# DRAM layout and DMA access patterns of the second layer's staging tensors (x1 residual, transposed x1 tiles) and of the local-index broadcast load

A Trainium2 kernel in raw Bass, reviewed for correctness before it was run.

## The reference

~~~python
import numpy as np
import jax
import jax.numpy as jnp
def _softmax(x, axis=-1):
    return jax.nn.softmax(x, axis=axis)
def _gelu(x):
    return jax.nn.gelu(x, approximate=True)
def _silu(x):
    return jax.nn.silu(x)
def _sigmoid(x):
    return jax.nn.sigmoid(x)
def _layernorm(x, axis=-1, eps=1e-05):
    m = jnp.mean(x, axis=axis, keepdims=True)
    v = jnp.var(x, axis=axis, keepdims=True)
    return (x - m) / jnp.sqrt(v + eps)
def _scatter_add(tgt, idx, src, axis=0):
    return tgt.at[idx].add(src)
def _segment_sum(src, seg, n):
    return jax.ops.segment_sum(src, seg, n)
kernel_name = 'mk_gnn_resnorm_d2_gnn_r8_fe4812'
def setup_inputs(seed: int=0):
    np.random.seed(seed)
    _w = jnp.asarray
    def _rec_inputs():
        import jax
        import jax.numpy as jnp
        _gk = jax.random.key(seed)
        x = -0.0002117 + 1 * jax.random.normal(jax.random.fold_in(_gk, 1), (12500, 256), jnp.float32)
        src = jax.random.randint(jax.random.fold_in(_gk, 2), (200000,), 0, 12500, jnp.int32)
        dst = jax.random.randint(jax.random.fold_in(_gk, 3), (200000,), 0, 12500, jnp.int32)
        _o = jnp.argsort(dst, stable=True)
        src = src[_o]
        dst = dst[_o]
        edge_weight = jax.random.uniform(jax.random.fold_in(_gk, 13), (200000,), jnp.float32, 0.0, 1)
        return (x, src, dst, edge_weight)
    x, src, dst, edge_weight = _rec_inputs()
    def _L0_gnn_setup():
        import jax, jax.numpy as jnp
        import numpy as np
        N = 12500
        E = 200000
        DIN = 256
        DOUT = 128
        H = 4
        DH = DOUT // H
        ORDER = 1
        EPS = 1e-09
        NEG_SLOPE = 0.2
        def _leaky(x):
            return jnp.where(x >= 0, x, NEG_SLOPE * x)
        key = jax.random.key(seed)
        ks = jax.random.split(key, 8)
        feat_in = jax.random.normal(ks[0], (N, DIN), jnp.float32)
        row = jax.random.randint(ks[1], (E,), 0, N)
        col = jax.random.randint(ks[2], (E,), 0, N)
        adj_vals = jax.random.uniform(ks[3], (E,), jnp.float32)
        W = jax.random.normal(ks[4], (ORDER + 1, H, DIN, DH), jnp.float32) * 0.05
        b = jnp.zeros((ORDER + 1, H, DH), jnp.float32)
        att = jax.random.normal(ks[5], (ORDER, H, 2 * DH), jnp.float32) * 0.05
        scale = jnp.ones((ORDER + 1, H, DH), jnp.float32)
        offset = jnp.zeros((ORDER + 1, H, DH), jnp.float32)
        return {'feat_in': feat_in, 'row': row, 'col': col, 'adj_vals': adj_vals, 'W': W, 'b': b, 'att': att, 'scale': scale, 'offset': offset}
    _L0_gnn_all = _L0_gnn_setup()
    _L0_gnn_in = {k: v for k, v in _L0_gnn_all.items() if k in ('W', 'b', 'att', 'scale', 'offset')}
    del _L0_gnn_all
    def _L1_gnn_setup():
        import jax, jax.numpy as jnp
        import numpy as np
        N_NODES = 1250
        N_EDGES = 40000
        IN_DIM = 256
        OUT_DIM = 256
        LN_EPS = 1e-05
        key = jax.random.key(seed)
        ks = jax.random.split(key, 4)
        x = jax.random.normal(ks[0], (N_NODES, IN_DIM), dtype=jnp.float32)
        edge_index = jax.random.randint(ks[1], (2, N_EDGES), 0, N_NODES, dtype=jnp.int64)
        W_msg = jax.random.normal(ks[2], (2 * IN_DIM, OUT_DIM), dtype=jnp.float32) / np.sqrt(2 * IN_DIM)
        b_msg = jnp.zeros((OUT_DIM,), dtype=jnp.float32)
        W_upd = jax.random.normal(ks[3], (IN_DIM + OUT_DIM, OUT_DIM), dtype=jnp.float32) / np.sqrt(IN_DIM + OUT_DIM)
        b_upd = jnp.zeros((OUT_DIM,), dtype=jnp.float32)
        gamma = jnp.ones((OUT_DIM,), dtype=jnp.float32)
        beta = jnp.zeros((OUT_DIM,), dtype=jnp.float32)
        return {'x': x, 'edge_index': edge_index, 'W_msg': W_msg, 'b_msg': b_msg, 'W_upd': W_upd, 'b_upd': b_upd, 'gamma': gamma, 'beta': beta}
    _L1_gnn_all = _L1_gnn_setup()
    _L1_gnn_in = {k: v for k, v in _L1_gnn_all.items() if k in ('W_msg', 'b_msg', 'W_upd', 'b_upd', 'gamma', 'beta')}
    del _L1_gnn_all
    return {'x': x, 'src': src, 'dst': dst, 'edge_weight': edge_weight, 'L0_gnn_W': _L0_gnn_in['W'], 'L0_gnn_b': _L0_gnn_in['b'], 'L0_gnn_att': _L0_gnn_in['att'], 'L0_gnn_scale': _L0_gnn_in['scale'], 'L0_gnn_offset': _L0_gnn_in['offset'], 'L1_gnn_W_msg': _L1_gnn_in['W_msg'], 'L1_gnn_b_msg': _L1_gnn_in['b_msg'], 'L1_gnn_W_upd': _L1_gnn_in['W_upd'], 'L1_gnn_b_upd': _L1_gnn_in['b_upd'], 'L1_gnn_gamma': _L1_gnn_in['gamma'], 'L1_gnn_beta': _L1_gnn_in['beta']}
def reference(x, src, dst, edge_weight, L0_gnn_W, L0_gnn_b, L0_gnn_att, L0_gnn_scale, L0_gnn_offset, L1_gnn_W_msg, L1_gnn_b_msg, L1_gnn_W_upd, L1_gnn_b_upd, L1_gnn_gamma, L1_gnn_beta):
    import jax
    import jax.numpy as jnp
    def _L0_gnn_ref(feat_in, row, col, adj_vals, W, b, att, scale, offset):
        import jax, jax.numpy as jnp
        import numpy as np
        N = 12500
        E = 200000
        DIN = 256
        DOUT = 128
        H = 4
        DH = DOUT // H
        ORDER = 1
        EPS = 1e-09
        NEG_SLOPE = 0.2
        def _leaky(x):
            return jnp.where(x >= 0, x, NEG_SLOPE * x)
        feat = jax.nn.relu(jnp.einsum('nd,ohdk->ohnk', feat_in, W) + b[:, :, None, :])
        feat_self = feat[0]
        feat_nei = feat[1]
        a_self, a_neigh = (att[0, :, :DH], att[0, :, DH:])
        att_s = _leaky(jnp.einsum('hnk,hk->hn', feat_self, a_self))
        att_n = _leaky(jnp.einsum('hnk,hk->hn', feat_nei, a_neigh))
        edge_w = (att_s[:, row] + att_n[:, col]) * adj_vals
        msgs = edge_w[..., None] * feat_nei[:, col, :]
        agg = jax.vmap(lambda m: jax.ops.segment_sum(m, row, num_segments=N))(msgs)
        feat = jnp.stack([feat_self, agg], axis=0)
        mean = feat.mean(axis=-1, keepdims=True)
        var = feat.var(axis=-1, keepdims=True) + EPS
        feat = (feat - mean) * scale[:, :, None, :] * jax.lax.rsqrt(var) + offset[:, :, None, :]
        per_order = feat.transpose(0, 2, 1, 3).reshape(ORDER + 1, N, H * DH)
        feat_out = jnp.concatenate([per_order[o] for o in range(ORDER + 1)], axis=1)
        return feat_out
    def _L1_gnn_ref(x, edge_index, W_msg, b_msg, W_upd, b_upd, gamma, beta):
        import jax, jax.numpy as jnp
        import numpy as np
        N_NODES = 1250
        N_EDGES = 40000
        IN_DIM = 256
        OUT_DIM = 256
        LN_EPS = 1e-05
        row, col = (edge_index[0], edge_index[1])
        msg_in = jnp.concatenate([x[row], x[col]], axis=-1)
        messages = jax.nn.relu(msg_in @ W_msg + b_msg)
        aggregated = jax.ops.segment_sum(messages, col, num_segments=x.shape[0])
        h = jax.nn.relu(jnp.concatenate([x, aggregated], axis=-1) @ W_upd + b_upd)
        mu = jnp.mean(h, axis=-1, keepdims=True)
        var = jnp.mean(jnp.square(h - mu), axis=-1, keepdims=True)
        return (h - mu) * jax.lax.rsqrt(var + LN_EPS) * gamma + beta
    edge_index = jnp.stack([src, dst])
    x = _layernorm(x + _L0_gnn_ref(x, src, dst, edge_weight, L0_gnn_W, L0_gnn_b, L0_gnn_att, L0_gnn_scale, L0_gnn_offset), axis=-1)
    x = _layernorm(x + _L1_gnn_ref(x, edge_index, L1_gnn_W_msg, L1_gnn_b_msg, L1_gnn_W_upd, L1_gnn_b_upd, L1_gnn_gamma, L1_gnn_beta), axis=-1)
    return x
_drawn_inputs = setup_inputs
def setup_inputs(seed=0):
    import zlib
    import numpy as np
    out = dict(_drawn_inputs(seed))
    spreads = {'L0_gnn_b': (0.0, 0.1),
     'L0_gnn_scale': (1.0, 0.2),
     'L0_gnn_offset': (0.0, 0.1),
     'L1_gnn_b_msg': (0.0, 0.1),
     'L1_gnn_b_upd': (0.0, 0.511),
     'L1_gnn_gamma': (1.0, 0.2),
     'L1_gnn_beta': (0.0, 0.1)}
    factors = {}
    for name, (base, spread) in spreads.items():
        noise = np.random.default_rng([zlib.crc32(name.encode()), seed]).standard_normal(out[name].shape)
        drawn = base * np.exp(spread * noise) if base else spread * noise
        out[name] = jnp.asarray(drawn.astype(out[name].dtype))
    for name, factor in factors.items():
        out[name] = (out[name] * factor).astype(out[name].dtype)
    return out
~~~

## The kernel before

This version passed the check below.

Parts that the change does not touch are left out, as marked.

~~~python
import concourse.bass as bass
from concourse import mybir
from contextlib import ExitStack
f32 = mybir.dt.float32
i32 = mybir.dt.int32
bf16 = mybir.dt.bfloat16
f16 = mybir.dt.float16
ALU = mybir.AluOpType
ACT = mybir.ActivationFunctionType
AX = mybir.AxisListType
N = 12500
E = 200000
NT = 98
NP = 49
LASTR = N - 97 * 128
NROW = NT * 128
CH = 1563
CROWS = 1664
NS = 1664
NGT = NS // 4
NG = 403
NC = 13
NH = 7
BL = 3
NB = 108
LANES = 116
COLS = 16
BE = LANES * COLS
NBC = NB * COLS
PC = 15
SLOT = 128 * PC
FW = 132
RW = FW + 2
PIECE = 5
NQ = 4
NPIECE = NQ * 128
MROWS = 210560
NGA = NT * NQ
NPART = 6
SH = COLS - 1 + COLS
LS = 125
LOOK = 3
DEEP = 10
EVS = ((0, 3), (3, 6), (6, 9), (9, 12), (12, 15))
NE = len(EVS)
HALVES = ((0, 9), (9, PC))
C_ID, C_IO, C_LT, C_PID, C_STEP, C_DUMP, C_LIM = 0, 128, 256, 384, 385, 398, 400
C_RK = C_LIM + NB
C_M1 = C_RK + 1
CW = C_M1 + 1
M16, M1, M64 = 201326592.0, 12582912.0, 805306368.0
AW = 12160
A_M = 3
A_ROW = A_M + 2
A_CNT = A_ROW + 4
A_FLAG = A_CNT + 2
A_TILE = A_FLAG + 8 + 14 + 2 + 4 + 1
A_CHUNK = A_TILE + 4
A_LOC = A_CHUNK + 15 + 1
P_TILE, P_NODE, P_DST = 11, 12, 16
S_PREP = P_DST + 1
B_DONE = 4
LAG = 2
I_NP = 3
I_NPT = I_NP + 1
I_PRE = I_NPT + 4
I_D = I_PRE + 2
I_DONE = I_D + 5
T_FLAG = 9
T_DONE = T_FLAG + 1
U_KEYS = {"u0": 4, "u1": 3}
U_EDGE = {"u0": 13, "u1": 12}
U_ROOT = 2 + 16
U_NORM = 7 + U_ROOT
U_X1 = 11 + U_ROOT + U_NORM
U_MID = U_X1 + 2
U_FIN = 5 + 2 * U_NORM
FIRSTS = [(2, c0, min(c0 + 4, NC)) for c0 in range(0, NC, 4)]
TABS = [(kind, c0, min(c0 + 4, NC)) for kind in range(2) for c0 in range(0, NC, 4)]
SHARED = {"b_" + n: ("s_" + m, NB) for n, m in (("hs", "oh"), ("me", "pr"), ("mm", "rk"), ("rc", "L"), ("rv", "F"), ("s2", "lb"), ("sc", "eq"),
# ... lines 81 to 93 left out
SHARED.update({"b_tr": ("a_mm", NP), "b_xt": ("a_hi", NP), "b_x": ("a_lo", NP), "b_xb": ("a_r", NP), "b_pq": ("a_m", NP)})
SHARED.update({"g_qm": ("s_tr", 4 * NB), "g_qc": ("s_sel", 4 * NB), "g_xq": ("tab", 16 * 8)})
def wait(e, sem, v):
    if isinstance(v, int):
# ... lines 98 to 114 left out
HEAD = 5
LAST_ROW = [min(33 * (p + 1) + HEAD, 4 * NG) for p in range(NP)]
FIRST_B = [8 * p + 12 for p in range(NP)]
B_STEPS = 22
E_END = FIRST_B[NP - 1] + B_STEPS
FIRST_F = [-(-n // 4) + 3 for n in LAST_ROW]
F_STEPS = 18
F_END = FIRST_F[NP - 1] + F_STEPS
def placed(first, steps, hurry):
    at = {}
    for p in range(NP):
        start, per = hurry.get(p, (steps, 1))
        for o in range(steps):
            g = first[p] + (o if o < start else start + (o - start) // per)
            at.setdefault(g, []).append((p, o))
    return at
AT_B = placed(FIRST_B, B_STEPS, {NP - 5: (14, 2), NP - 4: (8, 2), NP - 3: (0, 2), NP - 2: (0, 3)})
QL = 4
SPAN = 11
AT_F = placed(FIRST_F, F_STEPS, {NP - 4: (8, 2), NP - 3: (0, 2), NP - 2: (0, 3)})
def pq(p, n):
    return p + min(p, QL) + n
def ahead(j):
    return max(0, min(NP, int((4 * j + 3 + SPAN) / 16.5) // 2 + 1) - QL)
def dense(g, at):
    return at.get(g, ())
def sorting(body):
    for j in range(NB + DEEP):
        body(j)
def need(b):
    return min(NP - 1, (b + 1) // 2)
def uses(i, g, d, u):
    return i + ((g - d) // u + 1)
def gate(e, s):
    e.sem_inc(s, 1)
def known(j, *conditions):
    return isinstance(j, int) and any(f(j) for f in conditions)
def gnn(nc, x, xT, src, dst, ew, srcB, dstB, ewB, dst0, W0, b0, att, scale, offset, Wm, bm, Wu, bu, gam, bet, cst, out):
    ctx = ExitStack()
    with ctx:
        def sb(name, shape, dt=f32):
            return ctx.enter_context(nc.sbuf_tensor(name, shape, dt))
        sems = {}
        def S(name):
            name = SHARED[name][0] if name in SHARED else name
            if name not in sems:
                sems[name] = ctx.enter_context(nc.semaphore("q_" + name))
            return sems[name]
        def base(name):
            return SHARED[name][1] if name in SHARED else 0
        def waitn(e, name, v):
            if not isinstance(v, int) or v > 0:
                e.wait_ge(S(name), v + base(name))
        def dram(name, shape, dt=f32):
            return nc.dram_tensor(name, shape, dt).ap()
        srcT = dram("d_src", (CROWS, 128), i32)
        dstT = dram("d_dst", (CROWS, 128), i32)
        d_tile = dram("d_tile", (NC, 128), i32)
        d_t = dram("d_t", (NROW, FW))
        d_ts = dram("d_ts", (NROW, 3 * FW), bf16)
        d_m = dram("d_m", (MROWS * RW,))
        rows_m = d_m.rearrange("(a b) -> a b", b=RW)
        runs_m = d_m.rearrange("(a b c) -> a b c", b=PIECE, c=RW)
        zero_m = d_m[NB * SLOT * RW:MROWS * RW].rearrange("(a b) -> a b", b=256)
        acc0 = dram("d_acc0", (NROW + 128, 256))
        acc1 = dram("d_acc1", (NROW + 128, 256))
        d_b = dram("d_b", (3, 768), bf16)
        d_xp = dram("d_xp", (NROW, 256))
        d_x1 = dram("d_x1", (NROW, 256))
        d_p = dram("d_p", (NROW, 256))
        d_q = dram("d_q", (NROW, 256))
        d_y = dram("d_y", (NP * 128, 512))
        d_loc = dram("d_loc", (NS, 128), bf16)
        srcF, dstF = (t.rearrange("a b -> (a b)").rearrange("(a b c) -> a b c", b=128, c=1) for t in (srcT, dstT))
        big = sb("big", [128, NT + 1, 256])
        tabs = sb("tabs", [128, 3 * NGT * 4])
        scr = sb("scr", [128, 5008])
        has = sb("has", [128, NT])
        c = sb("cstb", [128, CW])
        ats = sb("ats", [128, NT, 4])
        trow = sb("trow", [NC, 128], i32)
        zer = sb("zer", [128, 256])
        flg = sb("flg", [128, 1], i32)
        ident = c[:, C_ID:C_ID + 128]
        iota = c[:, C_IO:C_IO + 128]
        ltri = c[:, C_LT:C_LT + 128]
        ones = sb("ones", [128, 128])
        onesb = sb("onesb", [3, 128], bf16)
        b3 = sb("b3", [3, 3, 256], bf16)
        w0 = sb("w0", [128, 2, 256])
        attb = sb("attb", [128, 256])
        scb = sb("scb", [128, 256])
        ofb = sb("ofb", [128, 256])
        A = sb("arena", [128, AW])
        small = sb("small", [128, 4, 112])
        wm = sb("wm", [128, 2, 512])
        wut = sb("wut", [128, 2, 256])
        bbt = sb("bbt", [128, 256])
        def carve(buf, start=0):
            at = [start]
            def take(*shape):
                n = 1
                for s in shape:
                    n *= s
                v = buf[:, at[0]:at[0] + n]
                at[0] += n
                assert at[0] <= buf.shape[1], at[0]
                if len(shape) == 1:
                    return v
                names = "abcd"[:len(shape)]
                return v.rearrange(f"p ({' '.join(names)}) -> p {' '.join(names)}",
                                   **{k: s for k, s in zip(names, shape)})
            return take
        PS = [ctx.enter_context(nc.psum_tensor(f"ps{i}", [128, 512], f32)) for i in range(8)]
        s_const, s_w, s_pad, s_tab, s_dl = (S(n) for n in ("const", "w", "pad", "tab", "dl"))
        s_A = S("A")
        s_Ap, s_At, s_tl = (S(n) for n in ("Ap", "At", "tl"))
        s_gate = {q.engine: S(f"gate{n}") for n, q in enumerate((nc.gpsimd, nc.vector, nc.scalar, nc.sync))}
        def go(e):
            gate(e, s_gate[e.engine])
        def q4(ap):
            return ap.rearrange("p (a b) -> p a b", a=4)
        def q2(ap):
            return ap.rearrange("p (a b) -> p a b", a=2)
        def b16(v):
            return v.bitcast(bf16)
        def h16(v):
            return v.bitcast(f16)
        def grid(v, n):
            return v.rearrange("p (a b) -> p a b", b=n)
        tabN, tabS, tabK = (grid(tabs[:, k * NGT * 4:(k + 1) * NGT * 4], 4) for k in range(3))
        tabS = tabS.bitcast(i32)
        take = carve(scr[:, :])
        bia = take(32)[0:24, :]
        brem = take(32)[0:24, :]
# ... lines 250 to 263 left out
        LB = [h16(take(NT // 2)) for _ in range(2)]
        LB2 = [h16(take(NT // 2)) for _ in range(2)]
        TOTS = [h16(take(64)) for _ in range(2)]
        EQ = [grid(h16(take(COLS * (COLS - 1) // 2)), COLS - 1) for _ in range(4)]
        RKP, U2 = (take(COLS) for _ in range(2))
        QD, CD = (grid(b16(take(COLS)), 2) for _ in range(2))
        DD = [grid(b16(take(COLS)), 2) for _ in range(2)]
        TMP = take(COLS)
        CNT = take(NB)
# ... lines 273 to 279 left out
        OHR = [b16(take(COLS * 64)).rearrange("p (c n) -> p c n", n=128) for _ in range(2)]
        VAL = [b16(take(COLS * NPART * COLS // 2)).rearrange("p (c n) -> p c n", n=NPART * COLS) for _ in range(2)]
        OHD = [b16(take(PC * 64)).rearrange("p (c n) -> p c n", n=128)]
        OHC = grid(b16(take(COLS * COLS // 2)), COLS)
        take = carve(flat, 256)
        vt = take(1600)
        NPA, NPC, NPQ, SI = (take(NB) for _ in range(4))
        NPT, DB, HU = (take(NT) for _ in range(3))
        kb, chk = (take(1) for _ in range(2))
        take = carve(tabs[:, :])
        OHS = [grid(h16(take(NT * COLS // 2)), NT) for _ in range(3)]
        PR = [grid(h16(take(NT * COLS // 2)), NT) for _ in range(2)]
        OHD.append(b16(take(PC * 64)).rearrange("p (c n) -> p c n", n=128))
        take = carve(scr[:, :])
        SELT = [b16(take(COLS * 64)).rearrange("p (c n) -> p c n", n=128) for _ in range(2)]
        SPL = [b16(take(3 * FW)).rearrange("p (b n) -> p b n", b=2) for _ in range(3)]
        RS = take(2, FW)
# ... lines 297 to 304 left out
        MK = h16(take(NPIECE // 2))
# ... lines 306 to 319 left out
        WI = take(NB).bitcast(i32)
# ... lines 321 to 325 left out
        TS = [take(2, FW) for _ in range(4)]
        UN = take(2, 128)
        FWN = [b16(take(3 * FW // 2)) for _ in range(2)]
        raw = take(3 * NBC)
        srB, dsB = (raw[:, k * NBC:(k + 1) * NBC].bitcast(i32) for k in range(2))
        wB = raw[:, 2 * NBC:3 * NBC]
        OHS.append(grid(h16(take(NT * COLS // 2)), NT))
        PT = [take(NPART - 1, COLS) for _ in range(4)]
        MSG = [raw[:, k * PC * RW:(k + 1) * PC * RW].rearrange("p (c w) -> p c w", w=RW) for k in range(2)]
        take = carve(A)
        XT0B = [take(2, 256) for _ in range(3)]
        X0 = [take(2, 256) for _ in range(2)]
        GB = [take(PIECE, RW) for _ in range(4)]
        US = take(2, 128)
        SQ0 = take(2, 128)
        SW = [take(PIECE, 256) for _ in range(2)]
        take(8320 - 8312)
        X1 = [take(2, 256) for _ in range(2)]
        XN = take(2, 256)
        XT1 = take(4, 128)
        PB = take(2, 256)
        YB, VV, XC1, SQ1, Z1 = (take(2, 128) for _ in range(5))
        def FS(j):
            return q2(PS[1 + j % 2][:, 0:256])
        def SD(j):
            return PS[1 + j % 2][:, 256:264]
        def so(g, a, n):
            return PS[0][:, 128 + 80 * (g % 4) + a:128 + 80 * (g % 4) + a + n]
        take = carve(A)
        G1 = [take(4, 256) for _ in range(8)]
        OH1 = [take(4, 128) for _ in range(4)]
        LBC = [b16(take(BL * 256)) for _ in range(2)]
        take = carve(scr[:, 0:4096])
        OT1 = [take(4, 128) for _ in range(2)]
        UH = [take(2, 256) for _ in range(3)]
        AT = take(4, 128)
        XTL = [take(4, 128) for _ in range(2)]
        take = carve(scr[:, 0:4096])
        SW.append(take(PIECE, 256))
        OHW = [take(PIECE, 128) for _ in range(3)]
        IT = [take(128) for _ in range(3)]
        TI = take(NT, NQ).bitcast(i32)
        XR = scr[:, 4096:4608].rearrange("p (a b) -> p a b", a=2)
        XTQ = q4(w0[:, :, :].rearrange("p a b -> p (a b)"))
        def turn(H, ring):
            return ring[H % len(ring)]
        QB = PS[0:3]
        AB = PS[3:7]
        PG = PS[7]
        WU = q4(wm[:, :, :].rearrange("p a b -> p (a b)"))
        WUB = wm[:, :, 0:256]
        GM, BB = attb[:, :], scb[:, :]
        take = carve(big[:, :, :].rearrange("p a b -> p (a b)"))
        uS = take(1600).bitcast(i32)
        uD = take(1600).bitcast(i32)
        uW = take(1600)
        ukf, uct, ufl, udk, uwc = (take(1) for _ in range(5))
        uki, uk2, uix = (take(1).bitcast(i32) for _ in range(3))
        uG, uQ, uM, uO = (take(256) for _ in range(4))
        uE, uL = take(128), take(128)
        vA, vX, vN, vT, vC, vS, vH = (take(256) for _ in range(7))
        vY, vV = take(128), take(128)
        vPQ = take(512)
        v1, v2, v3, v4, v5 = (take(4) for _ in range(5))
        v6 = take(4).bitcast(i32)
        def pair(t, j):
            return t[bass.ds(j * 256, 256), :].rearrange("(b p) c -> p b c", p=128)
        def sm(g, a, n):
            return small[:, g % 4, a:a + n]
        def sb2(p, a, n):
            return small[:, 2 + p % 2, a:a + n]
        def bc2(ap):
            return ap.unsqueeze(1).to_broadcast([128, 2, ap.shape[1]])
        hb = [128, 2, 4, 32]
        def h4(ap):
            return ap.rearrange("p b (h d) -> p b h d", h=4)
        def bh(ap):
            return ap.rearrange("p (b h) -> p b h", b=2)
        def four(rows, j):
            return rows[j // 32:j // 32 + 1, j % 32 * 4:j % 32 * 4 + 4]
        def done(j, last, lag=0):
            return isinstance(j, int) and not 0 <= j - lag < last
        def AC(p):
            return q2(PS[4 + p % 2][:, :])
        block = ctx.enter_context(nc.Block())
        def stored_own(e):
            for g in range(2):
                e.wait_ge(S(f"d_st{g}"), 16 * (25 - g))
        def stored_m(e):
            for g in range(2):
                for h in range(2):
                    e.wait_ge(S(f"s_st{g}{h}"), 16 * (NB // 2))
        def stored_p(e):
            e.wait_ge(S("b_s3"), 16 * NP)
        def stored_b(e):
            stored_own(e)
            stored_p(e)
            e.wait_ge(S("b_s1"), 16 * NP)
            e.wait_ge(S("b_s4"), 16 * NP)
        def finished(e):
            for g in range(3):
                e.wait_ge(S(f"g_st{g}"), 16 * (18 if g == 0 else 16))
        def unsorted(e, name, body):
            r = e.alloc_register(name)
            e.load([r], flg[0:1, 0:1])
            with e.If_ne(r, 0):
                body()
        @block.sync
        def _(e):
            e.dma_start(c[:, :], cst).then_inc(s_const, 16)
            def rows_in(t, s, n, sem):
                e.dma_start(t[0:112, :], s[0:112, :]).then_inc(sem, 16)
                e.dma_start(t[112:n, :], s[112:n, :]).then_inc(sem, 16)
            for n, b in enumerate((b0.rearrange("(a o) h d -> a (o h d)", a=1), bm.rearrange("(a n) -> a n", a=1),
                                   bu.rearrange("(a n) -> a n", a=1))):
                e.dma_start(bia[8 * n:8 * n + 8, :], b.rearrange("a (p c) -> (a p) c", p=8)).then_inc(S("s_br"), 16)
            rows_in(dst_i, dst.rearrange("(p c) -> p c", p=125), 125, S("s_dst"))
            rows_in(srB, srcB, LANES, S("s_in"))
            rows_in(wB, ewB, LANES, S("s_inw"))
            rows_in(dsB, dstB, LANES, S("s_ind"))
            e.dma_start(dbi, dst0.rearrange("(a b) -> a b", a=1).to_broadcast([128, NB])).then_inc(S("s_ind"), 16)
            for k in range(2):
                for o in range(2):
                    e.dma_start(w0[:, k, o * 128:(o + 1) * 128].rearrange("p (h d) -> p h d", h=4),
                                W0[o, :, k * 128:(k + 1) * 128, :].rearrange("h p d -> p h d")).then_inc(S("w0"), 16)
            for o in range(2):
                e.dma_start(attb[:, o * 128:(o + 1) * 128].rearrange("p (h d) -> p h d", h=4),
                            att[0:1, :, o * 32:(o + 1) * 32].to_broadcast([128, 4, 32])).then_inc(s_w, 16)
            e.dma_start(scb[:, :], scale.rearrange("(a o) h d -> a (o h d)", a=1).to_broadcast([128, 256])).then_inc(s_w, 16)
            e.dma_start(ofb[:, :], offset.rearrange("(a o) h d -> a (o h d)", a=1).to_broadcast([128, 256])).then_inc(s_w, 16)
            def loadt(p, buf, j, g):
# ... lines 457 to 484 left out
            e.wait_ge(S("s_bd"), 16)
            e.dma_start(b3[:, :, :], d_b.rearrange("k (n m) -> k n m", n=3)).then_inc(S("s_bd"), 16)
            def sort(j):
                if j == 8:
                    e.wait_ge(s_A, A_TILE)
                    e.dma_start(d_tile.rearrange("c p -> p c"), tI, allow_slow_non_contiguous=True).then_inc(s_tl, 16)
                if j == 10:
                    e.wait_ge(s_tl, 16)
                    e.dma_start(trow[:, :], d_tile).then_inc(s_tl, 16)
                if j in (40, 43):
                    h = (j - 40) // 3
                    e.wait_ge(S("lt"), h + 1)
                    n = min(NH, NC - h * NH)
                    e.dma_start(d_loc[h * NH * 128:(h * NH + n) * 128, :].rearrange("(c p) n -> p c n", p=128), grid(locT[:, 0:n * 128], 128))\
                     .then_inc(S("lc"), 16)
                k = j + 2 - LAG
                if 2 <= k < NP:
                    loadt("a", XT0, k, k)
                q = j - 3 - LAG
                if 0 <= q < NP:
                    waitn(e, "a_gm", q + 1)
                    e.dma_start(pair(d_t, q), TS[q % 4]).then_inc(S(f"a_ts{q % 4}"), 16)
                q = j - 5 - LAG
                if 0 <= q < NP:
                    waitn(e, "a_lo", q + 1)
                    e.dma_start(pair(d_ts, q), SPL[q % 3]).then_inc(S(f"a_sp{q % 3}"), 16)
                q = j - 9
                if 0 <= q < NB:
                    waitn(e, "s_id", 3 * (q + 1))
                    for h, (c0, c1) in enumerate(HALVES):
                        waitn(e, "s_ev", NE * q + (3 if h == 0 else NE))
                        e.dma_start(rows_m[q * SLOT:(q + 1) * SLOT, :].rearrange("(p c) w -> p c w", c=PC)[:, c0:c1, :], MSG[q % 2][:, c0:c1, :])\
                         .then_inc(S(f"s_st{q % 2}{h}"), 16)
            sorting(sort)
            e.wait_ge(S("tb"), T_DONE)
            def columns(j):
                waitn(e, "d_mm", j - 2)
                n = 256 if j < NP - 1 else 128 + LASTR
                e.dma_start(XT0B[j % 3][:, :, 0:n], xT.rearrange("(k p) n -> p k n", p=128)[:, :, j * 256:j * 256 + n])\
                 .then_inc(S(f"d_xt{j % 3}"), 16)
            columns(0)
            columns(1)
            for g in range(E_END):
                for j, o in owned(g):
                    if o == 0 and j + 2 < NP:
                        columns(j + 2)
                    if o == 5:
                        waitn(e, f"d_st{j % 2}", 16 * (j // 2))
                        if j < NP - 1:
                            e.dma_start(X0[j % 2], pair(x, j)).then_inc(S(f"d_in{j % 2}"), 16)
                        else:
                            e.dma_start(X0[j % 2][:, 0, :], x[j * 256:j * 256 + 128, :]).then_inc(S(f"d_in{j % 2}"), 16)
                            e.dma_start(X0[j % 2][0:LASTR, 1, :], x[j * 256 + 128:N, :]).then_inc(S(f"d_in{j % 2}"), 16)
                    if o == 11:
                        waitn(e, "d_x", j + 1)
                        e.dma_start(pair(d_xp, j), X0[j % 2]).then_inc(S(f"d_st{j % 2}"), 16)
                for p, o in dense(g, AT_B):
                    if o == 0:
                        waitn(e, f"d_st{p % 2}", 16 * (p // 2 + 1))
                        waitn(e, "b_s1", 16 * (p - 1))
                        e.dma_start(X1[p % 2], pair(d_xp, p)).then_inc(S(f"b_in{p % 2}"), 16)
                    if o == 14:
                        waitn(e, "b_xb", p + 1)
                        e.dma_start(pair(d_x1, p), X1[p % 2]).then_inc(S("b_s1"), 16)
                    if o == 17:
                        waitn(e, "b_pq", pq(p, 0) + 1)
                        e.dma_start(pair(d_p, p), PB).then_inc(S("b_s3"), 16)
                    if o == 15:
                        waitn(e, "b_xt", p + 1)
                        e.dma_start(d_y[p * 128:(p + 1) * 128, :], XT1.rearrange("p a b -> p (a b)")).then_inc(S("b_s4"), 16)
            stored_b(e)
            waitn(e, "b_x", NP)
            waitn(e, "b_mm", pq(NP, 0))
            waitn(e, "d_mm", NP)
            e.dma_start(WUB, Wu[256:512, :].rearrange("(k p) n -> p k n", p=128)).then_inc(s_w, 16)
            e.dma_start(GM, gam.rearrange("(a n) -> a n", a=1).to_broadcast([128, 256])).then_inc(s_w, 16)
            e.wait_ge(S("lc"), 32)
            def spread(n):
                waitn(e, "f_ot", BL * (n - 1))
                e.dma_start(LBC[n % 2], d_loc[4 * BL * n:4 * BL * (n + 1), :].rearrange("(o a) b -> o (a b)", o=1).to_broadcast([128, BL * 512]))\
                 .then_inc(S(f"f_l{n % 2}"), 16)
            spread(0)
            for g in range(F_END):
                if g % BL == 0 and BL * (g // BL + 1) < NG:
                    spread(g // BL + 1)
                for p, o in dense(g, AT_F):
                    if o == 0:
                        waitn(e, "g_mm", p - 1)
                        e.dma_start(XTL[p % 2].rearrange("p a b -> p (a b)"), d_y[p * 128:(p + 1) * 128, :]).then_inc(S(f"g_in{p % 2}"), 16)
                        if p + QL < NP:
                            waitn(e, "g_qm", p)
                            e.dma_start(XTQ.rearrange("p a b -> p (a b)"), d_y[(p + QL) * 128:(p + QL + 1) * 128, :]).then_inc(S("g_xq"), 16)
                    if o == 7:
                        waitn(e, "g_add", p)
                        e.dma_start(XR, pair(d_x1, p)).then_inc(S("g_x"), 16)
                    if o == 17:
                        waitn(e, "g_n2", 2 * (p + 1))
                        if p < NP - 1:
                            e.dma_start(pair(out, p), UH[p % 3]).then_inc(S(f"g_st{p % 3}"), 16)
                        else:
                            e.dma_start(out[p * 256:p * 256 + 128, :], UH[p % 3][:, 0, :]).then_inc(S(f"g_st{p % 3}"), 16)
                            e.dma_start(out[p * 256 + 128:N, :], UH[p % 3][0:LASTR, 1, :]).then_inc(S(f"g_st{p % 3}"), 16)
            finished(e)
        @block.gpsimd
        def _(e):
            e.memset(zer[:, :], 0.0).then_inc(s_pad, 1)
            e.memset(padi, -1).then_inc(s_pad, 1)
            e.memset(ones[:, :], 1.0).then_inc(s_pad, 1)
            e.memset(onesb[:, :], 1.0).then_inc(s_pad, 1)
            e.memset(tpad[:, :, 0:COLS - 1], -2.0).then_inc(S("s_tp"), 1)
            for k in range(4):
                e.wait_ge(s_const, 16)
                e.tensor_scalar(i512[:, 128 * k:128 * (k + 1)], iota, 128.0 * k, None, ALU.add).then_inc(S("s_i5"), 1)
            e.wait_ge(s_A, A_ROW)
            e.indirect_dma_start(out=row_i[0:NT + 1, :], out_offset=None, in_=dst.rearrange("(p c) -> p c", p=125),
                                 in_offset=bass.IndirectOffsetOnAxis(ap=ri[0:NT + 1, :], axis=0)).then_inc(S("Ar"), 16)
            e.wait_ge(S("s_prep"), P_TILE)
            e.tensor_copy(tpad[0:LANES, :, COLS - 1:SH], grid(tileA[0:LANES], COLS)).then_inc(S("s_tp"), 1)
            L = slice(0, LANES)
            def sort(j):
                q = j - 8
                if 0 <= q < NB:
                    k = need(q)
                    waitn(e, f"a_sp{k % 3}", 16 * (k // 3 + 1))
                    waitn(e, "s_ex", NE * (q - 1))
                    e.indirect_dma_start(out=FWN[q % 2], out_offset=None, in_=d_ts[0:256 * (k + 1), :],
                                         in_offset=bass.IndirectOffsetOnAxis(ap=WI[:, q:q + 1], axis=0)).then_inc(S(f"s_fw{q % 2}"), 16)
                q = j - 9
                if 0 <= q < NB:
                    waitn(e, "s_pt", 2 * (q + 1))
                    for h in range(2):
                        waitn(e, f"s_st{q % 2}{h}", 16 * (q // 2))
                    P = PT[q % 4]
                    e.tensor_tensor(MSG[q % 2][:, :, FW], P[:, 0, 0:PC], P[:, 1, 0:PC], ALU.add).then_inc(S("s_id"), 1)
                    waitn(e, "s_id", 3 * q)
                    e.tensor_tensor(TMP, P[:, 4, :], P[:, 3, :], ALU.add).then_inc(S("s_id"), 1)
                    waitn(e, "s_id", 3 * q + 2)
                    e.tensor_tensor(MSG[q % 2][:, :, FW + 1], P[:, 2, 0:PC], TMP[:, 0:PC], ALU.add).then_inc(S("s_id"), 1)
                q = j - 2
                if 0 <= q < NB:
                    waitn(e, "s_ts", q + 1)
                    e.tensor_copy(CNT[0:NT, q:q + 1], TOTS[q % 2][0:NT, 0:1]).then_inc(S("s_cn"), 1)
                if j == 7:
                    e.wait_ge(s_tab, 16 * 8)
                    e.wait_ge(s_A, A_CHUNK)
                if 0 <= j - 7 < 2 * NC:
                    k, cc = (j - 7) // NC, (j - 7) % NC
                    t, d = ((dstF, gD.bitcast(i32)), (srcF, gS.bitcast(i32)))[k]
                    e.indirect_dma_start(out=d[:, cc, :], out_offset=None, in_=t,
                                         in_offset=bass.IndirectOffsetOnAxis(ap=cI[:, cc:cc + 1], axis=1)).then_inc(S(f"Ag{k}"), 16)
            sorting(sort)
            stored_m(e)
            e.wait_ge(S("s_lz"), 32)
            def gath0(g):
                t, i = g // NQ, g % NQ
                waitn(e, "e_ti", t + 1)
                waitn(e, "e_u", g - 3)
                e.indirect_dma_start(out=GB[g % 4].rearrange("p a b -> p (a b)"), out_offset=None, in_=runs_m,
# ... lines 643 to 656 left out
            def slow():
# ... lines 658 to 682 left out
                def middle(j, g, i):
# ... lines 684 to 689 left out
                    go(e)
                    e.dma_start(d_x1[bass.ds(j * 128, 128), :], vN).then_inc(S("u_s"), 16)
                    waitn(e, "umv", j * U_MID + U_MID)
                    go(e)
# ... lines 694 to 700 left out
                def final(j, g, i):
# ... lines 702 to 704 left out
                    e.dma_start(vA, acc1[bass.ds(j * 128, 128), :]).then_inc(S("u_m"), 16)
                    e.dma_start(vX, d_x1[bass.ds(j * 128, 128), :]).then_inc(S("u_m"), 16)
                    waitn(e, "ufv", j * U_FIN + U_FIN)
                    go(e)
# ... lines 709 to 716 left out
        def _(e):
            def doubled(v):
                return v.unsqueeze(2).to_broadcast([LANES, NBC, 2])
            L = slice(0, LANES)
# ... lines 721 to 861 left out
            def node(p, o):
# ... lines 863 to 872 left out
                if o == 12:
# ... lines 874 to 876 left out
                    for b in range(2):
                        e.activation(XN[:, b, :], X1[p % 2][:, b, :], ACT.Identity,
                                     bias=sb2(p, 104 + b, 1), scale=sb2(p, 102 + b, 1)).then_inc(S("b_nm"), 1)
                if o == 14:
                    waitn(e, "b_mm", pq(p, 0))
                    waitn(e, "b_s4", 16 * p)
                    waitn(e, "b_tr", p + 1)
                    e.activation(XT1, q4(PS[3][:, :]), ACT.Copy).then_inc(S("b_xt"), 1)
                if o == 16:
                    waitn(e, "b_s3", 16 * p)
                    waitn(e, "b_mm", pq(p, 0) + 1)
                    e.activation(PB, q2(PS[3][:, :]), ACT.Copy).then_inc(S("b_pq"), 1)
                if o == 18 and p < QL:
                    waitn(e, "b_mm", pq(p, 1) + 1)
                    e.activation(big[:, 2 * p + 1:2 * p + 3, :], q2(PS[3][:, :]), ACT.Copy).then_inc(S("b_pq"), 1)
# ... lines 892 to 908 left out
            def node1(p, o):
# ... lines 910 to 921 left out
                if o == 7:
                    waitn(e, "g_v1", p + 1)
                    e.activation(sm(p, 100, 2), sm(p, 98, 2), ACT.Sqrt).then_inc(S("g_sq"), 1)
                    q = p + QL
                    if q < NP:
                        waitn(e, "g_qm", p + 1)
# ... lines 928 to 951 left out
        def _(e):
# ... lines 953 to 976 left out
            L = slice(0, LANES)
# ... lines 978 to 1090 left out
            def node(p, o):
                if o == 13:
# ... lines 1093 to 1098 left out
                    m.then_inc(S("b_tr"), 1)
                if o == 15 or (o == 17 and p < QL):
                    n = (o - 15) // 2
                    waitn(e, "b_xt", p + 1)
                    waitn(e, "b_pq", pq(p, n))
                    for b in range(2):
                        v = PS[3][:, b * 256:b * 256 + 256]
                        for k in range(2):
                            m = e.matmul(v, XT1[:, 2 * b + k, :], wm[:, k, n * 256:n * 256 + 256], start=(k == 0), stop=(n == 0 and k == 1))
                        if n == 1:
                            m = bias(v, 1)
# ... lines 1110 to 1135 left out
            def edge1(j):
                if 2 <= j < NG + 2:
                    waitn(e, "f_re", j - 1)
                    waitn(e, "f_oh", j - 1)
                    for h in range(2):
                        H = 2 * (j - 2) + h
# ... lines 1142 to 1146 left out
                if j < NG:
# ... lines 1148 to 1151 left out
                    for h in range(2):
                        H = 2 * j + h
# ... lines 1154 to 1158 left out
            def node1(p, o):
                if o == 0:
                    waitn(e, "g_re", p)
                    waitn(e, "g_qc", min(p, NP - QL))
                    waitn(e, "f_acc", min(LAST_ROW[p], 4 * NG))
                    for b in range(2):
# ... lines 1165 to 1167 left out
                if o == 2:
                    waitn(e, "g_at", p + 1)
                    if p == 0:
                        e.wait_ge(s_w, 16 * 8)
                    waitn(e, f"g_in{p % 2}", 16 * (p // 2 + 1))
                    for b in range(2):
                        v = PG[:, b * 256:(b + 1) * 256]
                        for k in range(2):
                            e.matmul(v, XTL[p % 2][:, 2 * b + k, :], wut[:, k, :], start=(k == 0), stop=False)
                        for k in range(2):
                            e.matmul(v, AT[:, 2 * b + k, :], WUB[:, k, :], start=False, stop=False)
                        m = bias(v, 2)
                    m.then_inc(S("g_mm"), 1)
                if o in (5, 6) and p + QL < NP:
                    b = o - 5
                    waitn(e, "g_re", p + 1)
                    waitn(e, "g_xq", 16 * (p + 1))
                    for k in range(2):
                        e.matmul(PG[:, b * 256:(b + 1) * 256], XTQ[:, 2 * b + k, :], wm[:, k, 256:512], start=(k == 0), stop=False)
                    m = bias(PG[:, b * 256:(b + 1) * 256], 1)
                    if b == 1:
# ... lines 1189 to 1231 left out
        def _(e):
# ... lines 1233 to 1242 left out
            L = slice(0, LANES)
# ... lines 1244 to 1462 left out
            B, K = slice(0, NT), slice(0, NB)
# ... lines 1464 to 1508 left out
            D = slice(0, 125)
# ... lines 1510 to 1584 left out
            def node(p, o):
# ... lines 1586 to 1615 left out
                if o == 7:
                    waitn(e, "b_z", p + 1)
                    waitn(e, "b_v", p + 1)
                    e.tensor_tensor(YB, Z1, bc2(scb[:, 128:256]), ALU.mult).then_inc(S("b_sc"), 1)
                x1 = X1[p % 2]
                if o == 8:
                    waitn(e, f"b_in{p % 2}", 16 * (p // 2 + 1))
# ... lines 1623 to 1653 left out
            def fits(j):
                b = j // BL
                if j % BL == 0:
                    waitn(e, f"f_l{b % 2}", 16 * (b // 2 + 1))
                waitn(e, "f_qe", 2 * (j - 1))
                e.tensor_scalar(OT1[j % 2].rearrange("p a b -> p (a b)"), LBC[b % 2][:, (j % BL) * 512:(j % BL + 1) * 512], c[:, C_PID:C_PID + 1], None, ALU.is_equal)\
                 .then_inc(S("f_ot"), 1)
            fits(0)
# ... lines 1662 to 1666 left out
            def add(j, ts, k):
                if ts:
                    H = 2 * (j - 3) + k // 2
# ... lines 1670 to 1681 left out
            def node1(p, o):
# ... lines 1683 to 1707 left out
                if o == 11:
                    e.wait_ge(S("g_x"), 16 * (p + 1))
                    waitn(e, "g_gm", p + 1)
                    e.tensor_tensor(u, u, XR, ALU.add).then_inc(S("g_add"), 1)
            for g in range(F_END):
                ts = tiles(g)
# ... lines 1714 to 1726 left out
            L = slice(0, LS)
# ... lines 1728 to 1842 left out
_INS = ['x', 'xT', 'src', 'dst', 'edge_weight', 'srcB', 'dstB', 'ewB', 'dst0', 'L0_gnn_W', 'L0_gnn_b', 'L0_gnn_att', 'L0_gnn_scale', 'L0_gnn_offset',
# ... lines 1844 to 1859 left out
def kernel(**inputs):
# ... lines 1861 to 1872 left out
    for name in _INS:
        a = _np.ascontiguousarray(laid[name] if name in laid else inputs[name])
        arrays[f"in_{name}_dram"] = a
        args.append(nc.dram_tensor(f"in_{name}_dram", a.shape, _mybir.dt.from_np(a.dtype), kind="ExternalInput").ap())
    a = constants()
    arrays["in_cst_dram"] = a
    args.append(nc.dram_tensor("in_cst_dram", a.shape, _mybir.dt.from_np(a.dtype), kind="ExternalInput").ap())
    args.append(nc.dram_tensor("out_0_dram", (N, 256), f32, kind="ExternalOutput").ap())
# ... lines 1881 to 1884 left out
~~~

## The change

The second layer parks two per-tile arrays in DRAM, the normalised residual and the transposed tile, and reads them back in the final phase. This version stores both in four widely spaced quarters of 32 partitions each, so that the DRAM side of each transfer has an outermost dimension of 4 and the copy runs on few DMA engines. The broadcast of local indices into `LBC` gets the same 4 × 32 shape. Tile contents, semaphores and issue order are meant to stay as they were.

~~~diff
--- before.py
+++ after.py
@@ -180,11 +180,12 @@
         acc1 = dram("d_acc1", (NROW + 128, 256))
         d_b = dram("d_b", (3, 768), bf16)
         d_xp = dram("d_xp", (NROW, 256))
         d_x1 = dram("d_x1", (NROW, 256))
+        d_xr = dram("d_xr", (4, NP * 32, 512))
         d_p = dram("d_p", (NROW, 256))
         d_q = dram("d_q", (NROW, 256))
-        d_y = dram("d_y", (NP * 128, 512))
+        d_y = dram("d_y", (4, NP * 32, 512))
         d_loc = dram("d_loc", (NS, 128), bf16)
         srcF, dstF = (t.rearrange("a b -> (a b)").rearrange("(a b c) -> a b c", b=128, c=1) for t in (srcT, dstT))
         big = sb("big", [128, NT + 1, 256])
         tabs = sb("tabs", [128, 3 * NGT * 4])
@@ -389,8 +390,10 @@
         v1, v2, v3, v4, v5 = (take(4) for _ in range(5))
         v6 = take(4).bitcast(i32)
         def pair(t, j):
             return t[bass.ds(j * 256, 256), :].rearrange("(b p) c -> p b c", p=128)
+        def quarters(t, p):
+            return t[:, p * 32:(p + 1) * 32, :]
         def sm(g, a, n):
             return small[:, g % 4, a:a + n]
         def sb2(p, a, n):
             return small[:, 2 + p % 2, a:a + n]
@@ -544,15 +547,15 @@
                         waitn(e, "b_s1", 16 * (p - 1))
                         e.dma_start(X1[p % 2], pair(d_xp, p)).then_inc(S(f"b_in{p % 2}"), 16)
                     if o == 14:
                         waitn(e, "b_xb", p + 1)
-                        e.dma_start(pair(d_x1, p), X1[p % 2]).then_inc(S("b_s1"), 16)
+                        e.dma_start(quarters(d_xr, p), X1[p % 2].rearrange("p a b -> p (a b)")).then_inc(S("b_s1"), 16)
                     if o == 17:
                         waitn(e, "b_pq", pq(p, 0) + 1)
                         e.dma_start(pair(d_p, p), PB).then_inc(S("b_s3"), 16)
                     if o == 15:
                         waitn(e, "b_xt", p + 1)
-                        e.dma_start(d_y[p * 128:(p + 1) * 128, :], XT1.rearrange("p a b -> p (a b)")).then_inc(S("b_s4"), 16)
+                        e.dma_start(quarters(d_y, p), XT1.rearrange("p a b -> p (a b)")).then_inc(S("b_s4"), 16)
             stored_b(e)
             waitn(e, "b_x", NP)
             waitn(e, "b_mm", pq(NP, 0))
             waitn(e, "d_mm", NP)
@@ -560,24 +563,24 @@
             e.dma_start(GM, gam.rearrange("(a n) -> a n", a=1).to_broadcast([128, 256])).then_inc(s_w, 16)
             e.wait_ge(S("lc"), 32)
             def spread(n):
                 waitn(e, "f_ot", BL * (n - 1))
-                e.dma_start(LBC[n % 2], d_loc[4 * BL * n:4 * BL * (n + 1), :].rearrange("(o a) b -> o (a b)", o=1).to_broadcast([128, BL * 512]))\
+                e.dma_start(LBC[n % 2], d_loc[4 * BL * n:4 * BL * (n + 1), :].rearrange("(o t a) b -> o t (a b)", o=1, t=1).to_broadcast([4, 32, BL * 512]))\
                  .then_inc(S(f"f_l{n % 2}"), 16)
             spread(0)
             for g in range(F_END):
                 if g % BL == 0 and BL * (g // BL + 1) < NG:
                     spread(g // BL + 1)
                 for p, o in dense(g, AT_F):
                     if o == 0:
                         waitn(e, "g_mm", p - 1)
-                        e.dma_start(XTL[p % 2].rearrange("p a b -> p (a b)"), d_y[p * 128:(p + 1) * 128, :]).then_inc(S(f"g_in{p % 2}"), 16)
+                        e.dma_start(XTL[p % 2].rearrange("p a b -> p (a b)"), quarters(d_y, p)).then_inc(S(f"g_in{p % 2}"), 16)
                         if p + QL < NP:
                             waitn(e, "g_qm", p)
-                            e.dma_start(XTQ.rearrange("p a b -> p (a b)"), d_y[(p + QL) * 128:(p + QL + 1) * 128, :]).then_inc(S("g_xq"), 16)
+                            e.dma_start(XTQ.rearrange("p a b -> p (a b)"), quarters(d_y, p + QL)).then_inc(S("g_xq"), 16)
                     if o == 7:
                         waitn(e, "g_add", p)
-                        e.dma_start(XR, pair(d_x1, p)).then_inc(S("g_x"), 16)
+                        e.dma_start(XR.rearrange("p a b -> p (a b)"), quarters(d_xr, p)).then_inc(S("g_x"), 16)
                     if o == 17:
                         waitn(e, "g_n2", 2 * (p + 1))
                         if p < NP - 1:
                             e.dma_start(pair(out, p), UH[p % 3]).then_inc(S(f"g_st{p % 3}"), 16)
~~~

## The check

The check is the build for the chip, then a run in the instruction-level simulator with its race detector on. The run must end, and the outputs must be finite and agree with the reference within bounds. The ways it can end:

A. it passes
B. a data race: two accesses to the same memory (SBUF, PSUM or DRAM) that nothing orders, a PSUM bank conflict among them
C. a semaphore race: a wait that different increments can meet, or an increment or clear that is not ordered with a wait and can change what the wait sees
D. deadlock or hang: instructions wait on each other for ever, whether the build finds the cycle, the simulator stops, or the run times out
E. NaN or inf turns up in an output or on the way
F. wrong values: finite, but they differ from the reference by more than the check allows
G. a read of memory that was never written or still holds another tile's data, or an access out of bounds
H. the build refuses the kernel: no space, an operand or instruction that the hardware rules do not allow, or a check of the builder such as low-precision accumulation
I. the chip stops the program with an error

## The review, before the run

**Element mapping.** `quarters(t, p)` is `t[:, p*32:(p+1)*32, :]`, shape [4, 32, 512], and the SBUF side is [128, 512]. Both walk 65536 elements. In row-major order partition 32q + r meets row (q, p·32 + r).
- `X1[p % 2]` is written as "p (a b)", and `XR` is read back as "p (a b)". `XT1` goes out and `XTL` or `XTQ` comes in the same way. Each round trip is the identity.
- The largest row is 49·32 = 1568 = `NP * 32`, so the slices fit. The `p + QL` load is guarded by `p + QL < NP`.
- Slices of different p are disjoint, although their address spans interleave. The earlier code already had interleaved stores in flight, in the two `HALVES` of one `rows_m` slot.

**d_x1 against d_xr.** The fast path used to store and reload `d_x1`; both ends now name `d_xr`. The remaining visible uses of `d_x1` are in `slow()`: `middle` writes `d_x1[bass.ds(j * 128, 128), :]` and `final` reads it. That path keeps its own copy in its own layout, so it never needs the fast path's store. No visible fast-path reader of `d_x1` is left.

**DRAM write before read.** Every store increments `b_s1` or `b_s4` by 16 per tile. `stored_b` on sync waits for 16·NP on both before the first `quarters` load. The counts are unchanged, with one DMA per tile and semaphore.

**SBUF reuse.**
- `XT1`: the scalar engine waits `b_s4` ≥ 16p before rewriting it, so one store is in flight at a time.
- `XTL`: `g_mm` ≥ p−1 covers tile p−2 in the same slot.
- `XTQ`: `g_qm` ≥ p. `XR`: `g_add` ≥ p. Each has one load in flight.
- `LBC`: `f_ot` ≥ BL(n−1) finishes batch n−2, and `f_l0` and `f_l1` are separate per slot.

**b_s1.** Two X1 buffers share this semaphore. In the steady schedule store p is issued at step 14, after load p+1 at step 8, so the wait `16 * (p - 1)` counts only issued stores.
- In the hurried tail, the store of NP−3 comes at its step 7. That is one step before load NP−2 waits for 16(NP−3), so stores NP−4 and NP−3 may both be in flight.
- The Trainium skill's DMA page says an HWDGE copy on k engines posts 16−k at once. With k = 4 the early 12 + 12 would weaken that wait on silicon.
- The order and the shared semaphore existed in the version that passed. All `b_s1` stores still have one shape on one queue. `b_s4` of NP−4, issued after that tile's X1 store, is also behind the `b_xt` wait of NP−3.
- This is a hardware worry more than a new fault under the check.

**Broadcast.** `d_loc[12n:12(n+1), :]` becomes [1, 1, 1536], then [4, 32, 1536] with two zero steps, against `LBC` [128, 1536] bf16. Sizes agree at 196608 elements. The last n is 134, and row 1620 is within 1664. If the two zero steps are merged, only the engine count changes.

**Build.** This deserves the least trust. All six edited transfers pair a rank-2 SBUF pattern with a rank-3 DRAM one, whereas the plain DMAs shown before had equal shapes. A builder that demands equal shapes would refuse them.
- The Trainium skill's DMA page picks the engine count from both patterns' slowest dimensions and describes the two sides as possibly split differently. Unequal shapes of equal size are therefore meaningful to the instruction.
- The SBUF side keeps partitions in dim 0, which avoids the known mis-addressing. The quarter step of 802816 elements is below the 1.6M step already used for `xT`.

**Numerics and hangs.** The same bytes reach the same places. No wait or increment was added or removed, so slower copies only delay consumers.

Chances: A 72%, B 5%, C 5%, D 1%, E 1%, F 3%, G 2%, H 10%, I 1%.

Forecast: A

## The result

The version failed with a semaphore race.

~~~text
SemaphoreRace: SP (I-1641) waits for semaphore $155 q_b_s1 >= 736, which can be met by SP (I-1626) (incremented it to 736) and also by SP (I-1634) (incremented it to 752): on hardware the wait may pass after either.
~~~

## The repair

A later version passed the same check. Against the failing version:

~~~diff
--- before.py
+++ after.py
@@ -521,39 +521,41 @@
             sorting(sort)
             e.wait_ge(S("tb"), T_DONE)
             def columns(j):
                 waitn(e, "d_mm", j - 2)
                 n = 256 if j < NP - 1 else 128 + LASTR
                 e.dma_start(XT0B[j % 3][:, :, 0:n], xT.rearrange("(k p) n -> p k n", p=128)[:, :, j * 256:j * 256 + n])\
                  .then_inc(S(f"d_xt{j % 3}"), 16)
             columns(0)
             columns(1)
+            kept = 0
             for g in range(E_END):
                 for j, o in owned(g):
                     if o == 0 and j + 2 < NP:
                         columns(j + 2)
                     if o == 5:
                         waitn(e, f"d_st{j % 2}", 16 * (j // 2))
                         if j < NP - 1:
                             e.dma_start(X0[j % 2], pair(x, j)).then_inc(S(f"d_in{j % 2}"), 16)
                         else:
                             e.dma_start(X0[j % 2][:, 0, :], x[j * 256:j * 256 + 128, :]).then_inc(S(f"d_in{j % 2}"), 16)
                             e.dma_start(X0[j % 2][0:LASTR, 1, :], x[j * 256 + 128:N, :]).then_inc(S(f"d_in{j % 2}"), 16)
                     if o == 11:
                         waitn(e, "d_x", j + 1)
                         e.dma_start(pair(d_xp, j), X0[j % 2]).then_inc(S(f"d_st{j % 2}"), 16)
                 for p, o in dense(g, AT_B):
                     if o == 0:
                         waitn(e, f"d_st{p % 2}", 16 * (p // 2 + 1))
-                        waitn(e, "b_s1", 16 * (p - 1))
+                        waitn(e, "b_s1", 16 * kept)
                         e.dma_start(X1[p % 2], pair(d_xp, p)).then_inc(S(f"b_in{p % 2}"), 16)
                     if o == 14:
                         waitn(e, "b_xb", p + 1)
+                        kept += 1
                         e.dma_start(quarters(d_xr, p), X1[p % 2].rearrange("p a b -> p (a b)")).then_inc(S("b_s1"), 16)
                     if o == 17:
                         waitn(e, "b_pq", pq(p, 0) + 1)
                         e.dma_start(pair(d_p, p), PB).then_inc(S("b_s3"), 16)
                     if o == 15:
                         waitn(e, "b_xt", p + 1)
                         e.dma_start(quarters(d_y, p), XT1.rearrange("p a b -> p (a b)")).then_inc(S("b_s4"), 16)
             stored_b(e)
             waitn(e, "b_x", NP)
~~~

## Which parts matter

Each of these was run through the same check:

- only the part of the repair at lines 530 to 530 (from `for g in range(E_END):`) of the failing version: failed with a semaphore race, as before
- the repair without its part at lines 547 to 547 (from `waitn(e, "b_s1", 16 * (p - 1))`) of the failing version: failed with a semaphore race, as before
- the repair without its part at lines 551 to 551 (from `e.dma_start(quarters(d_xr, p), X1[p % 2].rearrange("p a b -> p (a b)")`) of the failing version: passed the check

## Why

**The faulty wait.** On SP each `X1` load is preceded by `waitn(e, "b_s1", 16 * (p - 1))`, and each `X1` store adds 16 to `b_s1`. The threshold assumes that exactly p − 1 stores have been issued when load p comes up. If more have been issued, the surplus store can also supply increments towards the threshold.

**Steady schedule.** `FIRST_B` starts tile p at step 8p + 12. Load p is therefore at 8p + 12 and store p, at `o == 14`, at 8p + 26. Before load p, the stores issued are those of tiles 0 to p − 2, which is p − 1 stores. The wait asks for everything issued, so it is unambiguous.

**Tail.** `AT_B` hurries tiles 44 to 47 (`NP - 5` to `NP - 2`).
- Store 45 (start 372, `(8, 2)`) is at 372 + 8 + 3 = 383.
- Store 46 (start 380, `(0, 2)`) is at 380 + 7 = 387.
- Load 47 (`(0, 3)`) is at 388.

At step 388, 47 stores have been issued, worth 752, but load 47 waits for 16 · 46 = 736. Those are the tool's numbers: the store that brings the count to 736 is the 46th, tile 45, and the one to 752 is tile 46.

Load 48 has the same defect. Store 47 is at 388 + 4 = 392 and load 48 at 396, so 48 stores are issued against a wait for 752. The tool printed only the first case.

**Why it appeared now.** These waits and steps are unchanged. What changed for `b_s1` is the shape of its stores. `pair(d_x1, p)` had 128 as the slowest dimension on both sides. `quarters(d_xr, p)` has 4 against 128. By the Trainium skill's DMA page the engine count falls from 16 to 4, and the sequencer posts the other 12 increments at once. From 720, two such stores can give 744 before any of their data has landed, already above 736.

**The repair.** `kept` counts stores as they are issued, and the wait becomes `waitn(e, "b_s1", 16 * kept)`. At load 47 that is 752 and at load 48 it is 768. Each is the sum of all increments issued, so neither can be met early. For every earlier load the emitted wait is the same as before (none for tiles 0 and 1). This cures the ambiguity and restores the rule that the formula in p kept up to load 46.

**The parts.**
- `kept = 0` alone fails, as it must, since nothing reads it.
- The repair without the new wait line fails as before, so that line decides.
- The repair without `kept += 1` passes. There `kept` stays 0 and `waitn` emits nothing for 0, so the ambiguous wait is simply gone. What then orders the reuse of the slot is left open (below). With the increment, the wait itself covers every store issued so far.

**Not settled.**
- Why the check accepted the same wait with 16-engine stores. It may weigh the engine count, the order that other stores on the queue give, or whether both stores are outstanding in simulated time. By the same page, two 16-engine stores in flight on one semaphore can fill a count early too, so the old shape is no proof of a sound wait.
- Whether the reshaped `d_xr` store alone triggers it, or the reshaped `d_y` store contributes.
- What keeps load p off a slot still being read when no `b_s1` wait is emitted at all. That run passed, with the wait on `d_st` before load p still in place.

## On a chip

The DMA page warns of this pattern: two stores in flight on one semaphore can fill the count early, and load 47 writes `X1[1]`, the slot that store 45 reads. In the code, however, SP waits `b_xt` ≥ 47 at step 387, which follows ACT's wait for `b_s4` ≥ 736. The `d_y` store of tile 45 comes after its `X1` store on the same queue and, by that page's rules, the same four engines, so store 45 has probably landed by then. Harm at this wait is therefore not shown (not run on a chip).

## The review in hindsight

The review found the exact place: the tail, the load of NP−2, the wait for 16(NP−3), stores NP−4 and NP−3 both possibly in flight, and 12 + 12 early increments. It then dismissed it with "The order and the shared semaphore existed in the version that passed. All `b_s1` stores still have one shape on one queue." and called it "a hardware worry more than a new fault under the check".

That assumed the earlier pass carried over. The earlier pass covered stores with 128 outermost on both sides. The change replaced exactly that property, as the review's own k = 4 says. It also assumed that the check would hardly weigh what hardware may do with increments, although semaphore races were among the faults it could report.

Counting issued stores against the threshold, 47 against 46, and again 48 against 47 at the last load, showed a wait that two increments can meet. The same count holds for the version that passed, so it pointed to a failure only together with the changed store shape. The remark about `b_s4` and `b_xt` is a fair argument about the chip, but the checker gave it no credit in this version. C at 5% was too low, and least trust went to the build, which raised no objection.

## What to carry to other kernels

When several DMAs share one semaphore, compare each wait with the increments already issued at that point in program order; a smaller threshold may be met by more than one of them, unless something else has already shown that the earlier ones are complete. Recount wherever a schedule is compressed at its head or tail, because a closed formula in the tile number may hold only in the steady part. A change of DMA shape can expose such a wait, since it sets the engine count and how many increments come early, so an earlier pass does not carry over.
